# A change to a kernel

A Trainium2 kernel in raw Bass. Each change is traced through the code before it is run; then its result is given, and at the end why.

## The inputs

From the reference program:

~~~python
kernel_name = 'mk_decoder_preln_d2_seqx_r8_2b75ac'
~~~

The reference program's inputs, by name, type and shape:

~~~text
x: float32 [1, 1024, 128]
ctx_1024: float32 [1, 6404, 128]
L0_attn_Wq: float32 [128, 128]
L0_attn_bq: float32 [128]
L0_attn_Wk: float32 [128, 128]
L0_attn_bk: float32 [128]
L0_attn_Wv: float32 [128, 128]
L0_attn_bv: float32 [128]
L0_attn_Wfb: float32 [256, 128]
L0_attn_bfb: float32 [128]
L0_attn_Wo: float32 [128, 128]
L0_attn_bo: float32 [128]
L0_attn_g1: float32 [128]
L0_attn_b1: float32 [128]
L0_attn_g2: float32 [128]
L0_attn_b2: float32 [128]
L0_xattn_Wq: float32 [128, 128]
L0_xattn_bq: float32 [128]
L0_xattn_Wk: float32 [128, 128]
L0_xattn_bk: float32 [128]
L0_xattn_Wv: float32 [128, 128]
L0_xattn_bv: float32 [128]
L0_xattn_gamma: float32 [128]
L0_xattn_beta: float32 [128]
L0_ffn_w_freq_real: float32 [128, 128]
L0_ffn_w_freq_imag: float32 [128, 128]
L0_ffn_bias: float32 [128]
L1_attn_q_proj: float32 [128, 128]
L1_attn_k_proj: float32 [128, 128]
L1_attn_v_proj: float32 [128, 128]
L1_attn_o_proj: float32 [128, 128]
L1_xattn_W: float32 [128, 128]
L1_xattn_b: float32 [128]
L1_ffn_W1: float32 [8, 128, 512]
L1_ffn_b1: float32 [8, 512]
L1_ffn_W2: float32 [8, 512, 128]
L1_ffn_b2: float32 [8, 128]
L1_ffn_gate_W: float32 [128, 8]
L1_ffn_shared_W: float32 [128, 128]
L1_ffn_shared_b: float32 [128]
L1_ffn_gamma: float32 [128]
L1_ffn_beta: float32 [128]
~~~

## The kernel

This version passes the check below. Parts that the changes do not touch are left out, as marked.

~~~python
from contextlib import ExitStack
import concourse.bass as bass
from concourse import mybir
ALU = mybir.AluOpType
ACT = mybir.ActivationFunctionType
AX = mybir.AxisListType
F32 = mybir.dt.float32
F16 = mybir.dt.float16
BF16 = mybir.dt.bfloat16
P = 128
TOKENS = 1024
TT = TOKENS // P
HALF = 512
HT = HALF // P
# ... lines 15 to 17 left out
HEADS, HD = 16, 8
GROUPS = 4
HPG = HEADS // GROUPS
STRIP = 32
EXPERTS, HIDDEN = 8, 512
HC = HIDDEN // P
# ... lines 24 to 33 left out
WSCALE = 64.0
def decoder_kernel(nc, a, out):
    with ExitStack() as ctx:
        def sb(name, shape, dt=F32):
            return ctx.enter_context(nc.sbuf_tensor(name, shape, dt))
        def sem(name):
            return ctx.enter_context(nc.semaphore(name))
        PS = ctx.enter_context(nc.psum_tensor("PS", [P, 8, HALF], F32))
        X = sb("X", [P, TT, P])
        XN = sb("XN", [P, TT, P])
        XT = sb("XT", [P, TOKENS])
        NAT = sb("NAT", [P, TT, P])
        BIG = sb("BIG", [P, (KT + 1) * HALF])
# ... lines 47 to 52 left out
        RM = sb("RM", [P, 2, HALF])
        LS = sb("LS", [P, 2, HALF])
# ... lines 55 to 67 left out
        W = {n: SQUARES[:, k, :] for k, n in enumerate(SQ)}
        COLUMNS = sb("COLUMNS", [P, len(COLS)])
        C = {n: COLUMNS[:, k:k + 1] for k, n in enumerate(COLS)}
# ... lines 71 to 86 left out
        ident = W["ident"]
# ... lines 88 to 94 left out
        def norm_stage(src, dst, eps, scale=1.0, bias=0.0, turn=True, loaded=None, alongside=None):
# ... lines 96 to 100 left out
            with nc.Block() as block:
# ... lines 102 to 124 left out
                def _(pool):
                    for h in range(2):
                        own = slice(h * HT, (h + 1) * HT)
                        pool.wait_ge(s_var, 2 * n + h + 1)
                        pool.tensor_tensor(RS[:, own], VE[:, own], NEGHALF[:, own], ALU.pow).then_inc(s_rstd, 1)
                if alongside is not None:
                    block.sync(alongside)
                if turn:
                    @block.tensor
                    def _(pe):
                        for t in range(TT):
                            pe.wait_ge(s_normed, n * TT + t + 1)
                            pe.transpose(PS[:, t // HT, (t % HT) * P:(t % HT + 1) * P], dst[:, t, :],
                                         ident[:, :]).then_inc(s_turned, 1)
                    @block.scalar
                    def _(act):
                        for h in range(2):
                            act.wait_ge(s_turned, turns * TT + (h + 1) * HT)
                            act.activation(XT[:, h * HALF:(h + 1) * HALF], PS[:, h, :], ACT.Identity,
                                           bias=bias, scale=scale).then_inc(s_xt, 1)
        CN = work(0, KT, P)
# ... lines 146 to 149 left out
            def _(sp):
                sp.dma_start(X[:, :, :], a["x"][0].rearrange("(t p) d -> p t d", p=P)).then_inc(s_x, 16)
                sp.dma_start(SQUARES[:, 0:EARLY, :], a["squares"][:, 0:EARLY, :]).then_inc(s_sq, 16)
                sp.dma_start(CN, ctx_main).then_inc(s_ctx, 16)
                sp.dma_start(VTAIL[:, :], ctx_tail).then_inc(s_ctx, 16)
                sp.dma_start(SQUARES[:, EARLY:, :], a["squares"][:, EARLY:, :]).then_inc(s_late, 16)
                sp.dma_start(BF_ALL[:, :, :], a["bf_squares"]).then_inc(s_mask, 16)
            @block.scalar
            def _(act):
                act.dma_start(COLUMNS[:, :], a["columns"]).then_inc(s_vec, 16)
                act.dma_start(ROWS_ALL[:, :, :].rearrange("p k d -> p (k d)"), a["rows"].partition_broadcast(P)
                              ).then_inc(s_vec, 16)
            @block.gpsimd
            def _(pool):
                pool.memset(NEGHALF[:, :], -0.5).then_inc(s_const, 1)
                pool.memset(ONES[:, :], 1.0).then_inc(s_const, 1)
# ... lines 166 to 185 left out
        with nc.Block() as block:
# ... lines 187 to 209 left out
            def _(pool):
                for v in (LQ, LK, LV):
                    pool.memset(v[:, 0:2], 0.0).then_inc(s_pad, 1)
                    pool.memset(v[:, PADW - 2:PADW], 0.0).then_inc(s_pad, 1)
            @block.scalar
            def _(act):
                for i, (v, b) in enumerate(((LQ, "L0_attn_bq"), (LK, "L0_attn_bk"), (LV, "L0_attn_bv"))):
                    for h in range(2):
                        act.wait_ge(s_lp, 2 * i + h + 1)
                        act.activation(v[:, 2 + h * HALF:2 + (h + 1) * HALF], PS[:, 2 * i + h, :], ACT.Identity,
                                       bias=C[b][:, 0:1]).then_inc(s_lq, 1)
# ... lines 221 to 276 left out
                def _(pe):
                    for t in range(TT):
                        pe.matmul(PS[:, t // HT, (t % HT) * P:(t % HT + 1) * P], XT[:, t * P:(t + 1) * P],
                                  weight, start=True, stop=True).then_inc(s_lin, 1)
# ... lines 281 to 297 left out
                    def _(act):
                        for h in range(2):
                            act.wait_ge(s_linb, 2 * n + h + 1)
                            v = NAT[:, h * HT:(h + 1) * HT, :]
                            act.activation(v, v, ACT.Gelu).then_inc(s_ling, 1)
        linear_stage(W["L0_attn_Wo"][:, :], R["L0_attn_bo"][:, :], True)
        LOTS = (KT + 3) // 4
        with nc.Block() as block:
            @block.tensor
            def _(pe):
                pe.wait_ge(s_ctx, 32)
                for b in range(LOTS):
                    if b >= 4:
                        pe.wait_ge(s_ctx_lo, b - 3)
                    for t in range(4 * b, min(4 * b + 4, KT)):
                        mm = pe.transpose(PS[:, b % 4, (t % 4) * P:(t % 4 + 1) * P], CN[:, t, :], ident[:, :])
                    mm.then_inc(s_ctx_turned, 1)
                pe.transpose(PS[:, 4, 0:TAIL], VTAIL[:, :], ident[0:TAIL, 0:TAIL]).then_inc(s_ctx_turned, 1)
# ... lines 316 to 321 left out
            def _(act):
                for b in range(LOTS + 1):
                    src, cols = part(b)
                    act.wait_ge(s_ctx_turned, b + 1)
                    act.activation(CTH[:, cols], src, ACT.Copy).then_inc(s_ctx_hi, 1)
            @block.vector
            def _(dve):
                for b in range(LOTS + 1):
                    src, cols = part(b)
                    dve.wait_ge(s_ctx_hi, b + 1)
                    dve.tensor_tensor(CTL[:, cols], src, CTH[:, cols], ALU.subtract).then_inc(s_ctx_lo, 1)
# ... lines 333 to 341 left out
        QF = work(KT * HALF - TOKENS, TOKENS)
        CB = sb("CB", [P, TT])
        xc = {"n": 0}
        def query_stage(w_query, query_bias, w_fold, key_bias):
            n = xc["n"]
            with nc.Block() as block:
                @block.tensor
                def _(pe):
                    for h in range(2):
                        pe.matmul(PS[:, h, :], w_query, XT[:, h * HALF:(h + 1) * HALF], start=True,
                                  stop=True).then_inc(s_q, 1)
                    for h in range(2):
                        pe.wait_ge(s_qs, 2 * n + h + 1)
                        pe.matmul(PS[:, 2 + h, :], w_fold, QF[:, h * HALF:(h + 1) * HALF], start=True,
                                  stop=True).then_inc(s_qf, 1)
                    for t in range(TT):
                        mm = pe.matmul(PS[:, 4, t:t + 1], QF[:, t * P:(t + 1) * P], key_bias, start=True, stop=True)
                    mm.then_inc(s_cb, 1)
                @block.scalar
                def _(act):
                    for h in range(2):
                        act.wait_ge(s_q, 2 * n + h + 1)
                        act.activation(QF[:, h * HALF:(h + 1) * HALF], PS[:, h, :], ACT.Identity,
                                       bias=query_bias).then_inc(s_qs, 1)
                    for h in range(2):
                        act.wait_ge(s_qf, 2 * n + h + 1)
                        act.activation(QH[:, h * HALF:(h + 1) * HALF], PS[:, 2 + h, :], ACT.Copy).then_inc(s_qh, 1)
                @block.vector
                def _(dve):
                    for h in range(2):
                        dve.wait_ge(s_qh, 2 * n + h + 1)
                        dve.tensor_tensor(QL[:, h * HALF:(h + 1) * HALF], PS[:, 2 + h, :],
                                          QH[:, h * HALF:(h + 1) * HALF], ALU.subtract).then_inc(s_ql, 1)
                    dve.wait_ge(s_cb, n + 1)
                    dve.tensor_copy(CB[:, :], PS[:, 4, 0:TT]).then_inc(s_cbs, 1)
# ... lines 377 to 383 left out
        def attend_stage(values_of, scores_of):
# ... lines 385 to 397 left out
            def slot(j):
# ... lines 399 to 406 left out
            with nc.Block() as block:
# ... lines 408 to 423 left out
                def _(pe):
# ... lines 425 to 452 left out
                    if v is not None:
# ... lines 454 to 460 left out
                        for k in range(HT):
                            for e in summed:
                                mm = pe.matmul(PS[:, 7, v * HT + k:v * HT + k + 1], LS[:, e, k * P:(k + 1) * P],
                                               ONES[:, 0:1], start=(e == summed[0]), stop=(e == 1))
                        mm.then_inc(s_l, 1)
                    if s is not None:
# ... lines 467 to 470 left out
                        for k in range(HT):
                            mm = pe.transpose(PS[:, 7, k * P:(k + 1) * P], RM[:, 0, k * P:(k + 1) * P], ident[:, :])
# ... lines 473 to 477 left out
                def _(act):
# ... lines 479 to 482 left out
                    def keep(i, u):
# ... lines 484 to 488 left out
                        to = BIG[:, bass.ds(i * (STEP * HALF) + u * HALF, HALF)]
                        act.activation(to, PS[:, u % SCORE_BANKS, :], ACT.Copy).then_inc(s_scc, 1)
# ... lines 491 to 496 left out
                    if v is not None:
                        act.wait_ge(s_sub, vbase + TILES)
                        act.activation(tail_slot, tail_slot, ACT.Exp).then_inc(s_pr, 1)
                    if s is not None:
# ... lines 501 to 506 left out
                        act.activation(tail_slot, PS[0:TAIL, 0, :], ACT.Copy).then_inc(s_scc, 1)
# ... lines 508 to 511 left out
                def _(dve):
                    def shift(i, u):
                        j = i * STEP + u
                        dve.tensor_tensor(slot(j), slot(j), PS[:, 6, :], ALU.subtract).then_inc(s_sub, 1)
                    def add(i, u, first):
# ... lines 517 to 519 left out
                        if first and k == 0:
                            dve.tensor_copy(LS[:, 0, :], slot(j)).then_inc(s_sv, 1)
                        else:
                            dve.wait_ge(s_sv, dbase + i * len(dsums) + k)
                            dve.tensor_tensor(LS[:, 0, :], slot(j), LS[:, 0, :], ALU.add).then_inc(s_sv, 1)
                    def maximum(i, u, first):
# ... lines 526 to 528 left out
                        if first and u < 2:
                            dve.tensor_copy(r, slot(j)).then_inc(s_mx, 1)
                        else:
                            dve.wait_ge(s_mx, sbase + j - 1)
                            dve.tensor_tensor(r, slot(j), r, ALU.max).then_inc(s_mx, 1)
# ... lines 534 to 560 left out
                    if s is not None:
                        dve.wait_ge(s_mt, ns + 1)
                        dve.tensor_reduce(MX[:, :], PS[:, 7, :].rearrange("p (k q) -> p k q", q=P), AX.X,
# ... lines 564 to 570 left out
                        for k in range(HT):
                            dve.tensor_scalar(DG[:, k, :], ident[:, :], MX[:, k:k + 1], None,
# ... lines 573 to 575 left out
                if v is not None:
                    @block.gpsimd
                    def _(pool):
                        def part(i, u, first):
# ... lines 580 to 584 left out
                            if first and k == 0:
                                pool.tensor_copy(LS[:, 1, :], slot(j)).then_inc(s_sp, 1)
                            else:
                                pool.wait_ge(s_sp, pbase + i * len(psums) + k)
                                pool.tensor_tensor(LS[:, 1, :], slot(j), LS[:, 1, :], ALU.add).then_inc(s_sp, 1)
# ... lines 590 to 598 left out
        def mix_stage(w_value, meanwhile=None, loads=None):
            n = xc["n"]
            with nc.Block() as block:
# ... lines 602 to 606 left out
                def _(pe):
                    for t in range(TT):
                        pe.matmul(PS[:, t // HT, (t % HT) * P:(t % HT + 1) * P], OT[:, t * P:(t + 1) * P],
                                  w_value, start=True, stop=True).then_inc(s_on, 1)
                @block.vector
                def _(dve):
                    for t in range(TT):
                        dve.wait_ge(s_on, n * TT + (t // HT + 1) * HT)
                        dve.tensor_scalar(NAT[:, t, :], PS[:, t // HT, (t % HT) * P:(t % HT + 1) * P],
                                          RL[:, t:t + 1], None, ALU.mult).then_inc(s_of, 1)
# ... lines 617 to 625 left out
        KS = work16(8192, PAIRS_ALL, TOKENS)
        VA = work(12288, TT, HEADS, STRIP)
# ... lines 628 to 631 left out
        AT = [AT3[:, g, :] for g in range(GROUPS - 1)] + [OT[:, :]]
# ... lines 633 to 637 left out
        MXP = sb("MXP", [P, HT, HPG, 3], BF16)
        MP = sb("MP", [3 * HPG, HALF], BF16)
        s_cq0, s_ck1, s_cv0 = (sem(n) for n in ("causal_q_cleared", "causal_k_ones", "causal_v_set"))
# ... lines 641 to 649 left out
        norm_stage(X, XN, 1e-5)
# ... lines 651 to 653 left out
        s_ew = sem("elementwise_chain")
        ew = {"n": 0}
        def elementwise_stage(ops):
            with nc.Block() as block:
                @block.vector
                def _(dve):
                    for o, i0, i1, op in ops:
                        if ew["n"]:
                            dve.wait_ge(s_ew, ew["n"])
                        dve.tensor_tensor(o, i0, i1, op).then_inc(s_ew, 1)
                        ew["n"] += 1
        def over_tokens(row):
            return row[:, :].unsqueeze(1).broadcast_to([P, TT, P])
        N3, X3, XN3 = NAT[:, :, :], X[:, :, :], XN[:, :, :]
        elementwise_stage([(N3, N3, over_tokens(R["L0_xattn_bv"]), ALU.add), (N3, N3, XN3, ALU.add)])
        norm_stage(NAT, NAT, 1e-5, turn=False)
        elementwise_stage([(N3, N3, over_tokens(R["L0_xattn_gamma"]), ALU.mult),
                           (N3, N3, over_tokens(R["L0_xattn_beta"]), ALU.add), (X3, X3, N3, ALU.add)])
        s_fa, s_fac, s_fm, s_fmc = (sem(n) for n in ("mix_parts", "mix_parts_copied", "mix_matrix", "mix_matrix_copied"))
        with nc.Block() as block:
            block.gpsimd(clear_queries)
            @block.tensor
            def _(pe):
                pe.matmul(PS[:, 0, 0:P], W["wr"][:, :], W["cos"][:, :], start=True, stop=False)
                pe.matmul(PS[:, 0, 0:P], W["wi"][:, :], W["sin"][:, :], start=False, stop=True).then_inc(s_fa, 1)
                pe.matmul(PS[:, 1, 0:P], W["wi"][:, :], W["cos"][:, :], start=True, stop=False)
                pe.matmul(PS[:, 1, 0:P], W["wr"][:, :], W["nsin"][:, :], start=False, stop=True).then_inc(s_fa, 1)
                pe.wait_ge(s_fac, 2)
                pe.matmul(PS[:, 2, 0:P], AMT[:, 0, :], W["cos"][:, :], start=True, stop=False)
                pe.matmul(PS[:, 2, 0:P], AMT[:, 1, :], W["nsin"][:, :], start=False, stop=True).then_inc(s_fm, 1)
            @block.scalar
            def _(act):
                for k in range(2):
                    act.wait_ge(s_fa, k + 1)
                    act.activation(AMT[:, k, :], PS[:, k, 0:P], ACT.Copy).then_inc(s_fac, 1)
                act.wait_ge(s_fm, 1)
                act.activation(MIX[:, :], PS[:, 2, 0:P], ACT.Copy, scale=1.0 / P).then_inc(s_fmc, 1)
        norm_stage(X, XN, 1e-5)
        linear_stage(MIX[:, :], R["L0_ffn_bias"][:, :], False, lambda pool: ones_in_keys(pool, 0))
        norm_stage(X, XN, 1e-5)
        s_cp, s_ch, s_cr1, s_cm, s_cl, s_cv, s_cst, s_cst2 = (sem(n) for n in (
            "causal_projected", "causal_high", "causal_rest", "causal_middle", "causal_low", "causal_values",
            "causal_stacked", "causal_keys_high_stacked"))
        with nc.Block() as block:
# ... lines 698 to 711 left out
            def _(pool):
                ones_in_keys(pool, 1)
                stack(pool, KS, KP, 1, (0, 2, 4), ((s_ch, 4),), s_cst2)
            @block.tensor
            def _(pe):
                for u in range(4):
                    w = W["wqc_t"] if u < 2 else W["wkc_t"]
                    pe.matmul(PS[:, u, :], w[:, :], XT[:, (u % 2) * HALF:(u % 2 + 1) * HALF], start=True,
                              stop=True).then_inc(s_cp, 1)
                for t in range(TT):
                    pe.matmul(PS[:, 4 + t // HT, (t % HT) * P:(t % HT + 1) * P], XT[:, t * P:(t + 1) * P],
                              W["wvc_t"][:, :], start=True, stop=True).then_inc(s_cp, 1)
            def parts(u):
                cols = slice((u % 2) * HALF, (u % 2 + 1) * HALF)
                return [(QP if u < 2 else KP)[:, k, cols] for k in range(3)]
            @block.scalar
            def _(act):
                for u in range(4):
                    act.wait_ge(s_cp, u + 1)
                    act.activation(parts(u)[0], PS[:, u, :], ACT.Copy).then_inc(s_ch, 1)
                for u in range(4):
                    act.wait_ge(s_cr1, u + 1)
                    act.activation(parts(u)[1], RST[:, u % 2, :], ACT.Copy).then_inc(s_cm, 1)
                stack(act, KS, KP, 1, (1, 5, 3), ((s_ch, 4), (s_cm, 4), (s_cl, 4)), s_cst)
            @block.vector
            def _(dve):
# ... lines 738 to 742 left out
                def low(u):
# ... lines 744 to 747 left out
                low(0)
                rest(2)
                low(1)
                rest(3)
                low(2)
                low(3)
# ... lines 754 to 760 left out
            def _(sp):
                stack(sp, QS, QP, 0, (0, 1, 3, 2, 5, 4), ((s_ch, 2), (s_cm, 2), (s_cl, 2)), s_cst)
        s_c1, s_c1m, s_c1j, s_c1k, s_c1n, s_c1q = (sem(n) for n in (
            "causal_rows", "causal_rows_used", "causal_row_max_joined", "causal_max_rest", "causal_max_part",
            "causal_q_with_max"))
        s_c2, s_c2e, s_c2v, s_c2a = (sem(n) for n in ("causal_scores", "causal_probs", "causal_mixed", "causal_mix_kept"))
        SHORT_AT_END = 2
        LOT = ([(g, 0) for g in range(GROUPS - SHORT_AT_END)] + [(g, 1) for g in range(GROUPS)]
# ... lines 769 to 791 left out
        def plan():
# ... lines 793 to 795 left out
            for n in range(N2):
                quota = 0.0
                for lot in range(LOTS):
                    steps = START2[lot] - 2 - n
                    if turn_at[lot] > done:
                        need = sum(item_work(i) for i in ITEMS[done:turn_at[lot]])
                        mine = columns(LOT[STEPS2[n][0]][1], STEPS2[n][1])[1]
                        span = sum(columns(LOT[STEPS2[m][0]][1], STEPS2[m][1])[1] for m in range(n, n + max(steps, 1)))
                        quota = max(quota, need * mine / span)
# ... lines 805 to 813 left out
        AHEAD, WITH_STEP = plan()
        BANK = [((4, 5, 7, 0, 1, 2, 3)[j % 7] if j < AHEAD else (4, 5, 7)[j % 3]) for j in range(len(ITEMS))]
        USER_BEFORE = [max([m for m in range(j) if BANK[m] == BANK[j]], default=None) for j in range(len(ITEMS))]
        with nc.Block() as block:
            @block.tensor
            def _(pe):
                def pass1(j):
# ... lines 821 to 823 left out
                    if item[0] == "turn":
                        pe.wait_ge(s_c1n, 3 * (item[1] + 1))
                        for t in range(HT):
                            mm = pe.matmul(PS[0:3 * HPG, b, t * P:(t + 1) * P],
                                           MXP[:, t, :, :].rearrange("p i k -> p (i k)"), IDB[:, :],
                                           start=True, stop=True)
                        mm.then_inc(s_c1, 1)
# ... lines 831 to 839 left out
                def scores(n, pair):
# ... lines 841 to 851 left out
                    for a in range(2):
                        mm = pe.matmul(PS[:, b + a, 0:width], KS[:, 2 * g + pair, k * P:(k + 1) * P],
                                       QS[:, g * HPG + 2 * pair + a, h * HALF + first:(h + 1) * HALF],
                                       start=not diagonal, stop=True, skip_group_check=True)
                    mm.then_inc(s_c2, 1)
                def values(n):
# ... lines 858 to 863 left out
                    for i in range(HPG):
                        mm = pe.matmul(PS[STRIP * i:STRIP * (i + 1), 6, first:HALF], VA[:, k, g * HPG + i, :],
                                       PB[:, n % 3, i, 0:width], start=(k == 0),
                                       stop=(k == (h + 1) * HT - 1), skip_group_check=True)
                    mm.then_inc(s_c2v, 1)
# ... lines 869 to 873 left out
                for n in range(N2):
# ... lines 875 to 877 left out
                    mine = WITH_STEP[n]
                    scores(n, 0)
                    for j in mine[:len(mine) // 2]:
                        pass1(j)
                    scores(n, 1)
                    for j in mine[len(mine) // 2:]:
# ... lines 884 to 888 left out
            def _(act):
                def keep(lot):
                    g, h = LOT[lot]
                    act.wait_ge(s_c2v, END2[lot])
                    act.activation(AT[g][:, h * HALF:(h + 1) * HALF], PS[:, 6, :], ACT.Copy).then_inc(s_c2a, 1)
                for n in range(N2):
                    lot, k = STEPS2[n]
                    first, width = columns(LOT[lot][1], k)
                    for pair in range(2):
# ... lines 898 to 900 left out
                        act.activation(PB[:, n % 3, 2 * pair:2 * pair + 2, 0:width],
                                       PS[:, 2 * pair:2 * pair + 2, 0:width], ACT.Exp,
                                       scale=float(HD) ** -0.5).then_inc(s_c2e, 1)
# ... lines 904 to 907 left out
            def _(dve):
# ... lines 909 to 914 left out
                for j, item in enumerate(ITEMS):
# ... lines 916 to 925 left out
                    dve.tensor_reduce(MXC[:, lot, t % HT, i:i + 1, c], PS[:, BANK[j], 0:row_width(t, c)], AX.X,
                                      ALU.max).then_inc(s_c1m, 1)
            @block.gpsimd
            def _(pool):
                for lot, (g, h) in enumerate(LOT):
                    high, middle, low = (MXP[:, :, :, k] for k in range(3))
# ... lines 932 to 941 left out
                    pool.tensor_copy(high, MXN[:, :, :]).then_inc(s_c1n, 1)
                    pool.wait_ge(s_c1n, 3 * lot + 1)
                    pool.tensor_tensor(MXN[:, :, :], MXN[:, :, :], high, ALU.subtract).then_inc(s_c1k, 1)
# ... lines 945 to 949 left out
                    pool.tensor_copy(low, MXN[:, :, :]).then_inc(s_c1n, 1)
# ... lines 951 to 953 left out
            def _(sp):
                for lot, (g, h) in enumerate(LOT):
                    sp.wait_ge(s_c1m, ITEMS.index(("turn", lot)) + 1)
                    if lot >= 1:
                        sp.wait_ge(s_c1q, 16 * HPG * lot)
                    for i in range(HPG):
                        row = HROWS * (i % 2) + MAXROW
                        sp.dma_start(QS[row:row + 3, g * HPG + i, h * HALF:(h + 1) * HALF],
                                     MP[3 * i:3 * (i + 1), :]).then_inc(s_c1q, 16)
        s_ct1, s_cr, s_ca, s_ct2, s_ca2, s_co, s_cx = (sem(n) for n in (
# ... lines 964 to 968 left out
        with nc.Block() as block:
            @block.tensor
            def _(pe):
                for t in range(TT):
                    if t >= 4:
                        pe.wait_ge(s_ca, t - 3)
                    for g in range(GROUPS):
                        mm = pe.transpose(PS[:, t % 4, g * P:(g + 1) * P], AT[g][:, t * P:(t + 1) * P], ident[:, :])
                    mm.then_inc(s_ct1, 1)
                for t in range(TT):
                    pe.wait_ge(s_ca, t + 1)
                    pe.transpose(PS[:, 4 + t // HT, (t % HT) * P:(t % HT + 1) * P], AN[:, t, :],
                                 ident[:, :]).then_inc(s_ct2, 1)
# ... lines 982 to 986 left out
            def _(act):
                for h in range(2):
                    act.wait_ge(s_ct2, (h + 1) * HT)
                    act.activation(ANT[:, h * HALF:(h + 1) * HALF], PS[:, 4 + h, :], ACT.Copy).then_inc(s_ca2, 1)
            @block.vector
            def _(dve):
# ... lines 993 to 1000 left out
                for h in range(2):
                    dve.wait_ge(s_co, (h + 1) * HT)
                    v = X[:, h * HT:(h + 1) * HT, :]
                    dve.tensor_tensor(v, PS[:, 6 + h, :].rearrange("p (t d) -> p t d", d=P), v, ALU.add).then_inc(s_cx, 1)
        ACC = work(0, TT, P)
        HID = work(1024, 2, HC, HALF)
        RAW = work(5120, 2, 2, HIDDEN)
        B1 = work(7168, EXPERTS * HC)
        B1S = work(7208, 2, HC)
        B2 = work(7232, P)
        GW = work(7360, EXPERTS)
        LG = work(7424, TT, EXPERTS)
        G1 = work(7488, TT, EXPERTS, EXPERTS)
        G2 = work(8000, TT, EXPERTS, EXPERTS)
        LOW = work(8512, EXPERTS, EXPERTS)
        RK = work(8576, TT, EXPERTS)
        S8 = work(8640, TT)
        CMB = work(8704, TT, EXPERTS)
        CMT = work(8768, TOKENS)
        def half_words(at, n):
            return BIG[:, at:at + n // 2].bitcast(F16)
        XH, XL = half_words(9792, TOKENS), half_words(10304, TOKENS)
        WH, WL = (half_words(at, 4 * HIDDEN).rearrange("p (s w h) -> p s w h", s=2, w=2) for at in (10816, 11840))
        HH, HL = (half_words(at, 2 * HC * HALF).rearrange("p (h c q) -> p h c q", h=2, c=HC) for at in (12864, 14912))
        s_wa, s_wb, s_ws, s_wh, s_wl, s_xh, s_xl = (sem(n) for n in (
            "expert_weights_a", "expert_weights_b", "expert_weights_scaled", "expert_weights_high",
            "expert_weights_low", "expert_x_high", "expert_x_low"))
        FACTORS = sb("FACTORS", [P, 2])
        def load_expert(sp, e, k):
            s = s_wa if k == 0 else s_wb
            sp.dma_start(RAW[:, k, 0, :], a["L1_ffn_W1"][bass.ds(e, 1), :, :].rearrange("e d h -> d (e h)")
                         ).then_inc(s, 16)
            sp.dma_start(RAW[:, k, 1, :].rearrange("p (c d) -> p c d", d=P),
                         a["L1_ffn_W2"][bass.ds(e, 1), :, :].rearrange("e (c p) d -> p (e c) d", p=P)
                         ).then_inc(s, 16)
        def split_expert(pool, i, k):
            e = i * 2 + k
            def by(k):
                return FACTORS[:, k:k + 1].unsqueeze(2).broadcast_to([P, 2, HIDDEN])
            raw, high, low = RAW[:, k, :, :], WH[:, k, :, :], WL[:, k, :, :]
            pool.wait_ge(s_wa if k == 0 else s_wb, 32 * i + 32)
            pool.tensor_tensor(raw, raw, by(1), ALU.mult).then_inc(s_ws, 1)
            pool.wait_ge(s_ws, e + 1)
            pool.tensor_tensor(high, raw, by(0), ALU.mult).then_inc(s_wh, 1)
            pool.wait_ge(s_wh, e + 1)
            pool.tensor_tensor(low, raw, high, ALU.subtract).then_inc(s_wl, 1)
        s_fs, s_sb, s_gw, s_b1, s_gl, s_gc, s_ge, s_ct, s_ctc, s_sg, s_b2 = (sem(n) for n in (
            "factors_set", "shared_biased", "gate_loaded", "hidden_biases_loaded", "gate_logits", "gate_chain", "gate_exp", "combine_turned", "combine_kept",
            "shared_gelu", "bias_mixed"))
        def load_gate_and_first(sp):
            sp.dma_start(GW, a["L1_ffn_gate_W"]).then_inc(s_gw, 16)
            sp.dma_start(LOW.rearrange("p a b -> p (a b)"), a["lower"].partition_broadcast(P)).then_inc(s_gw, 16)
            sp.dma_start(B2[0:EXPERTS, :], a["L1_ffn_b2"]).then_inc(s_gw, 16)
            load_expert(sp, 0, 0)
            sp.dma_start(B1, a["b1_cols"]).then_inc(s_b1, 16)
            load_expert(sp, 1, 1)
        norm_stage(X, XN, 1e-5)
        query_stage(W["w1x_t"][:, :], C["L1_xattn_b"][:, 0:1], W["L1_xattn_W"][:, :], C["L1_xattn_b"][:, 0:1])
        attend()
# ... lines 1060 to 1089 stand in the diff
                    half = slice(h * HALF, (h + 1) * HALF)
# ... lines 1091 to 1104 stand in the diff
                dve.tensor_reduce(S8, LG, AX.X, ALU.add).then_inc(s_gc, 1)
                dve.wait_ge(s_gc, 3)
                dve.reciprocal(S8, S8).then_inc(s_gc, 1)
                dve.wait_ge(s_gc, 4)
                dve.tensor_tensor(LG, LG, across(S8), ALU.mult).then_inc(s_gc, 1)
                dve.wait_ge(s_gc, 5)
                mine = LG.unsqueeze(3).broadcast_to([P, TT, EXPERTS, EXPERTS])
                other = LG.unsqueeze(2).broadcast_to([P, TT, EXPERTS, EXPERTS])
                dve.tensor_tensor(G1, other, mine, ALU.is_gt).then_inc(s_gc, 1)
                dve.tensor_tensor(G2, other, mine, ALU.is_equal).then_inc(s_gc, 1)
                dve.wait_ge(s_gc, 7)
                dve.wait_ge(s_gw, 48)
                dve.tensor_tensor(G2, G2, LOW.unsqueeze(1).broadcast_to([P, TT, EXPERTS, EXPERTS]),
                                  ALU.mult).then_inc(s_gc, 1)
                dve.wait_ge(s_gc, 8)
                dve.tensor_tensor(G1, G1, G2, ALU.add).then_inc(s_gc, 1)
                dve.wait_ge(s_gc, 9)
                dve.tensor_reduce(RK, G1, AX.X, ALU.add).then_inc(s_gc, 1)
                dve.wait_ge(s_gc, 10)
                dve.scalar_tensor_tensor(out=CMB, in0=RK, scalar=1.5, in1=LG, op0=ALU.is_lt,
                                         op1=ALU.mult).then_inc(s_gc, 1)
                dve.wait_ge(s_gc, 11)
                dve.tensor_reduce(S8, CMB, AX.X, ALU.add).then_inc(s_gc, 1)
                dve.wait_ge(s_gc, 12)
# ... lines 1129 to 1236 stand in the diff
                    dve.scalar_tensor_tensor(out=ACC.rearrange("p t d -> p (t d)").rearrange("p (h q) -> p h q", h=2),
                                             in0=NAT[:, :, :].rearrange("p t d -> p (t d)").rearrange(
                                                 "p (h q) -> p h q", h=2),
                                             scalar=0.5, in1=PS[:, 6:8, :], op0=ALU.mult, op1=ALU.add).then_inc(s_ai, 1)
                    dve.wait_ge(s_ai, 1)
                    dve.wait_ge(s_ctc, 2)
                def low(i, k):
                    h = k % 2
                    for c in range(HC):
                        dve.wait_ge(s_hh, (i * UPP + k) * HC + c + 1)
                        dve.tensor_tensor(HL[:, h, c, :], HID[:, h, c, :], HH[:, h, c, :],
                                          ALU.subtract).then_inc(s_hl, 1)
                def accumulate(i, k):
                    slot, h = k // 2, k % 2
                    dve.wait_ge(s_y, (i * UPP + k + 1) * HT)
                    for t in range(HT):
                        v = ACC[:, h * HT + t, :]
                        dve.scalar_tensor_tensor(out=v, in0=PS[:, 4 + k % 2, t * P:(t + 1) * P],
                                                 scalar=CMB[:, h * HT + t, bass.ds(i * 2 + slot, 1)], in1=v,
                                                 op0=ALU.mult, op1=ALU.add).then_inc(s_acc, 1)
                def step(i, first):
                    for k in range(UPP):
                        low(i, k)
                        if first and k == 0:
                            start_accumulator()
                        if k > 0:
                            accumulate(i, k - 1)
                        elif not first:
# ... lines 1265 to 1271 stand in the diff
                    step(i, False)
                accumulate(PAIRS - 1, UPP - 1)
        norm_stage(ACC, NAT, 1e-5, turn=False)
        elementwise_stage([(N3, N3, over_tokens(R["L1_ffn_gamma"]), ALU.mult),
                           (N3, N3, over_tokens(R["L1_ffn_beta"]), ALU.add), (X3, X3, N3, ALU.add)])
        with nc.Block() as block:
            @block.sync
            def _(sp):
                sp.dma_start(out[0].rearrange("(t p) d -> p t d", p=P), X[:, :, :]).then_inc(s_out, 16)
                sp.wait_ge(s_out, 16)
def kernel(**inputs):
    import ml_dtypes
    import numpy as np
    import concourse.bacc as bacc
    from concourse.bass_utils import run_bass_kernel_spmd
    f = {k: np.ascontiguousarray(v) for k, v in inputs.items()}
    bf16 = ml_dtypes.bfloat16
    f["xwk_t"] = f["L0_xattn_Wk"].T
    f["w1x_t"] = f["L1_xattn_W"].T
    for name, w in (("wqc_t", "L1_attn_q_proj"), ("wkc_t", "L1_attn_k_proj")):
        f[name] = f[w].reshape(HEADS // 2, 2, HD, P).transpose(1, 2, 0, 3).reshape(P, P).T
    f["wvc_t"] = f["L1_attn_v_proj"].T
    f["woc_t"] = f["L1_attn_o_proj"].T
    f["b1_cols"] = f["L1_ffn_b1"].reshape(EXPERTS * HC, P).T
    k = np.arange(P)
    turn = 2.0 * np.pi * (np.outer(k, k) % P) / P
    f["ident"] = np.eye(P, dtype=np.float32)
    f["cos"] = np.cos(turn).astype(np.float32)
    f["sin"] = np.sin(turn).astype(np.float32)
    f["nsin"] = -f["sin"]
    f["blocks"] = np.kron(np.eye(HEADS), np.ones((HD, HD))).astype(np.float32)
# ... lines 1303 to 1309 left out
    e = np.arange(EXPERTS)
# ... lines 1311 to 1323 left out
~~~

## The check

Each version is built for the chip and then run in the instruction-level simulator with its race detector on. The run must end, and the outputs must be finite and agree with the reference within bounds. A version can fail by a data race, a semaphore race, a deadlock, NaN or inf, wrong values, a read of memory that it has not written, or a refusal by the build. The simulator fills memory that was never written with NaN and refuses most reads of bytes that still belong to an earlier tile.

## Change 1, to the kernel above

~~~diff
--- before.py
+++ after.py
@@ -1060,30 +1060,125 @@
         mix_stage(ident[:, :], loads=load_gate_and_first)
         elementwise_stage([(X3, X3, N3, ALU.add)])
         norm_stage(X, XN, 1e-5)
+        s_ai, s_bc, s_h, s_hg, s_hh, s_hl, s_y, s_acc = (sem(n) for n in (
+            "accumulator_started", "expert_biases_set", "expert_hidden", "expert_gelu",
+            "expert_gelu_high", "expert_gelu_low", "expert_out", "expert_added"))
+        PAIRS = EXPERTS // 2
+        UPP = 4
         with nc.Block() as block:
+            @block.sync
+            def _(sp):
+                with sp.Fori(1, PAIRS) as i:
+                    for k in range(2):
+                        sp.wait_ge(s_wl, i * 2 + k - 1)
+                        load_expert(sp, i * 2 + k, k)
             @block.gpsimd
             def _(pool):
                 pool.memset(FACTORS[:, 0:1], 1.0).then_inc(s_fs, 1)
                 pool.memset(FACTORS[:, 1:2], WSCALE).then_inc(s_fs, 1)
                 pool.wait_ge(s_fs, 2)
                 split_expert(pool, 0, 0)
+                split_expert(pool, 0, 1)
+                with pool.Fori(1, PAIRS) as i:
+                    for k in range(2):
+                        pool.wait_ge(s_y, HT * (UPP * (i - 1) + 2 * k + 2))
+                        split_expert(pool, i, k)
             @block.tensor
             def _(pe):
+                def mix_biases():
+                    pe.wait_ge(s_gc, 14)
+                    for t in range(TT):
+                        mm = pe.transpose(PS[0:EXPERTS, 6 + t // HT, (t % HT) * P:(t % HT + 1) * P], CMB[:, t, :],
+                                          ident[:, :])
+                    mm.then_inc(s_ct, 1)
+                    pe.wait_ge(s_ctc, 1)
+                    for t in range(TT):
+                        mm = pe.matmul(PS[:, 6 + t // HT, (t % HT) * P:(t % HT + 1) * P],
+                                       CMT[0:EXPERTS, t * P:(t + 1) * P], B2[0:EXPERTS, :], start=True, stop=True)
+                    mm.then_inc(s_b2, 1)
+                def product(o, high, low, rhs_high, rhs_low, start, stop):
+                    pe.matmul(o, high, rhs_high, start=start, stop=False)
+                    pe.matmul(o, high, rhs_low, start=False, stop=False)
+                    return pe.matmul(o, low, rhs_high, start=False, stop=stop)
+                def hidden(i, k, first):
+                    slot, h = k // 2, k % 2
+                    half = slice(h * HALF, (h + 1) * HALF)
+                    if h == 0:
+                        pe.wait_ge(s_wl, i * 2 + slot + 1)
+                    for c in range(HC):
+                        if not (first and k == 0):
+                            pe.wait_ge(s_hh, (i * UPP + k - 1) * HC + c + 1)
+                        cols = slice(c * P, (c + 1) * P)
+                        product(PS[:, c, :], WH[:, slot, 0, cols], WL[:, slot, 0, cols], XH[:, half], XL[:, half],
+                                True, True).then_inc(s_h, 1)
+                def output(i, k, early):
+                    slot, h = k // 2, k % 2
+                    pe.wait_ge(s_hl, (i * UPP + k + 1) * HC)
+                    if not early:
+                        pe.wait_ge(s_acc, (i * UPP + k - 1) * HT)
+                    else:
+                        pe.wait_ge(s_sb, 1)
+                    for t in range(HT):
+                        for c in range(HC):
+                            cols, mine = slice(c * P, (c + 1) * P), slice(t * P, (t + 1) * P)
+                            mm = product(PS[:, 4 + k % 2, mine], HH[:, h, c, mine], HL[:, h, c, mine],
+                                         WH[:, slot, 1, cols], WL[:, slot, 1, cols], c == 0, c == HC - 1)
+                        mm.then_inc(s_y, 1)
+                def step(i, first):
+                    for k in range(UPP):
+                        hidden(i, k, first)
+                        if first and k == 0:
+                            mix_biases()
+                        if k > 0:
+                            output(i, k - 1, first and k - 1 < 2)
+                        elif not first:
+                            output(i - 1, UPP - 1, False)
                 pe.wait_ge(s_gw, 48)
                 for t in range(TT):
-                    mm = pe.matmul(PS[:, 0, t * EXPERTS:(t + 1) * EXPERTS], XT[:, t * P:(t + 1) * P], GW,
+                    mm = pe.matmul(PS[:, 7, t * EXPERTS:(t + 1) * EXPERTS], XT[:, t * P:(t + 1) * P], GW,
                                    start=True, stop=True)
                 mm.then_inc(s_gl, 1)
                 for t in range(TT):
-                    mm = pe.matmul(PS[:, 1 + t // HT, (t % HT) * P:(t % HT + 1) * P], XT[:, t * P:(t + 1) * P],
+                    mm = pe.matmul(PS[:, 4 + t // HT, (t % HT) * P:(t % HT + 1) * P], XT[:, t * P:(t + 1) * P],
                                    W["L1_ffn_shared_W"][:, :], start=True, stop=True)
                 mm.then_inc(s_gl, 1)
+                pe.wait_ge(s_xh, 2)
+                pe.wait_ge(s_xl, 2)
+                step(0, True)
+                with pe.Fori(1, PAIRS) as i:
+                    step(i, False)
+                output(PAIRS - 1, UPP - 1, False)
+            @block.scalar
+            def _(act):
+                def step(i, first):
+                    for k in range(UPP):
+                        slot, h = k // 2, k % 2
+                        if h == 0:
+                            act.activation(B1S[:, slot, :], B1[:, bass.ds(i * (2 * HC) + slot * HC, HC)],
+                                           ACT.Copy).then_inc(s_bc, 1)
+                            act.wait_ge(s_bc, i * 2 + slot + 1)
+                        if not (first and k < 2):
+                            act.wait_ge(s_y, (i * UPP + k - 1) * HT)
+                        for c in range(HC):
+                            act.wait_ge(s_h, (i * UPP + k) * HC + c + 1)
+                            bias = B1S[:, slot, c:c + 1]
+                            act.activation(HID[:, h, c, :], PS[:, c, :], ACT.Gelu, bias=bias,
+                                           scale=1.0 / WSCALE).then_inc(s_hg, 1)
+                            act.activation(HH[:, h, c, :], PS[:, c, :], ACT.Gelu, bias=bias,
+                                           scale=1.0 / WSCALE).then_inc(s_hh, 1)
+                for h in range(2):
+                    half = slice(h * HALF, (h + 1) * HALF)
+                    act.activation(XH[:, half], XT[:, half], ACT.Copy).then_inc(s_xh, 1)
+                act.wait_ge(s_gc, 2)
+                act.activation(LG, LG, ACT.Exp).then_inc(s_ge, 1)
+                act.wait_ge(s_sb, 1)
+                act.activation(NAT[:, :, :], NAT[:, :, :], ACT.Gelu).then_inc(s_sg, 1)
+                act.wait_ge(s_b1, 16)
+                step(0, True)
+                with act.Fori(1, PAIRS) as i:
+                    step(i, False)
             @block.vector
             def _(dve):
-                steps = [0]
-                def chained(instruction):
-                    instruction.then_inc(s_gc, 1)
-                    steps[0] += 1
                 def across(v):
                     return v.unsqueeze(2).broadcast_to([P, TT, EXPERTS])
                 for h in range(2):
@@ -1091,14 +1186,14 @@
                     dve.wait_ge(s_xh, h + 1)
                     dve.tensor_tensor(XL[:, half], XT[:, half], XH[:, half], ALU.subtract).then_inc(s_xl, 1)
                 dve.wait_ge(s_gl, 1)
-                dve.tensor_reduce(S8, PS[:, 0, 0:TT * EXPERTS].rearrange("p (t e) -> p t e", e=EXPERTS), AX.X,
+                dve.tensor_reduce(S8, PS[:, 7, 0:TT * EXPERTS].rearrange("p (t e) -> p t e", e=EXPERTS), AX.X,
                                   ALU.max).then_inc(s_gc, 1)
                 dve.wait_ge(s_gc, 1)
-                dve.tensor_tensor(LG, PS[:, 0, 0:TT * EXPERTS].rearrange("p (t e) -> p t e", e=EXPERTS),
+                dve.tensor_tensor(LG, PS[:, 7, 0:TT * EXPERTS].rearrange("p (t e) -> p t e", e=EXPERTS),
                                   across(S8), ALU.subtract).then_inc(s_gc, 1)
                 dve.wait_ge(s_gl, 2)
                 dve.tensor_tensor(NAT[:, :, :].rearrange("p (h t) d -> p h t d", h=2),
-                                  PS[:, 1:3, :].rearrange("p h (t d) -> p h t d", d=P),
+                                  PS[:, 4:6, :].rearrange("p h (t d) -> p h t d", d=P),
                                   R["L1_ffn_shared_b"][:, :].unsqueeze(1).unsqueeze(1).broadcast_to([P, 2, HT, P]),
                                   ALU.add).then_inc(s_sb, 1)
                 dve.wait_ge(s_ge, 1)
@@ -1129,108 +1224,6 @@
                 dve.reciprocal(S8, S8).then_inc(s_gc, 1)
                 dve.wait_ge(s_gc, 13)
                 dve.tensor_tensor(CMB, CMB, across(S8), ALU.mult).then_inc(s_gc, 1)
-            @block.scalar
-            def _(act):
-                for h in range(2):
-                    half = slice(h * HALF, (h + 1) * HALF)
-                    act.activation(XH[:, half], XT[:, half], ACT.Copy).then_inc(s_xh, 1)
-                act.wait_ge(s_gc, 2)
-                act.activation(LG, LG, ACT.Exp).then_inc(s_ge, 1)
-                act.wait_ge(s_sb, 1)
-                act.activation(NAT[:, :, :], NAT[:, :, :], ACT.Gelu).then_inc(s_sg, 1)
-        s_ai, s_bc, s_h, s_hg, s_hh, s_hl, s_y, s_acc = (sem(n) for n in (
-            "accumulator_started", "expert_biases_set", "expert_hidden", "expert_gelu", "expert_gelu_high", "expert_gelu_low", "expert_out", "expert_added"))
-        PAIRS = EXPERTS // 2
-        UPP = 4
-        with nc.Block() as block:
-            @block.sync
-            def _(sp):
-                with sp.Fori(1, PAIRS) as i:
-                    for k in range(2):
-                        sp.wait_ge(s_wl, i * 2 + k - 1)
-                        load_expert(sp, i * 2 + k, k)
-            @block.gpsimd
-            def _(pool):
-                split_expert(pool, 0, 1)
-                with pool.Fori(1, PAIRS) as i:
-                    for k in range(2):
-                        pool.wait_ge(s_y, HT * (UPP * (i - 1) + 2 * k + 2))
-                        split_expert(pool, i, k)
-            @block.tensor
-            def _(pe):
-                def product(o, high, low, rhs_high, rhs_low, start, stop):
-                    pe.matmul(o, high, rhs_high, start=start, stop=False)
-                    pe.matmul(o, high, rhs_low, start=False, stop=False)
-                    return pe.matmul(o, low, rhs_high, start=False, stop=stop)
-                def hidden(i, k, first):
-                    slot, h = k // 2, k % 2
-                    half = slice(h * HALF, (h + 1) * HALF)
-                    if h == 0:
-                        pe.wait_ge(s_wl, i * 2 + slot + 1)
-                    for c in range(HC):
-                        if not (first and k == 0):
-                            pe.wait_ge(s_hh, (i * UPP + k - 1) * HC + c + 1)
-                        cols = slice(c * P, (c + 1) * P)
-                        product(PS[:, c, :], WH[:, slot, 0, cols], WL[:, slot, 0, cols], XH[:, half], XL[:, half],
-                                True, True).then_inc(s_h, 1)
-                def output(i, k, early):
-                    slot, h = k // 2, k % 2
-                    pe.wait_ge(s_hl, (i * UPP + k + 1) * HC)
-                    if not early:
-                        pe.wait_ge(s_acc, (i * UPP + k - 1) * HT)
-                    for t in range(HT):
-                        for c in range(HC):
-                            cols, mine = slice(c * P, (c + 1) * P), slice(t * P, (t + 1) * P)
-                            mm = product(PS[:, 4 + k % 2, mine], HH[:, h, c, mine], HL[:, h, c, mine],
-                                         WH[:, slot, 1, cols], WL[:, slot, 1, cols], c == 0, c == HC - 1)
-                        mm.then_inc(s_y, 1)
-                def mix_biases():
-                    for t in range(TT):
-                        mm = pe.transpose(PS[0:EXPERTS, 4 + t // HT, (t % HT) * P:(t % HT + 1) * P], CMB[:, t, :],
-                                          ident[:, :])
-                    mm.then_inc(s_ct, 1)
-                    pe.wait_ge(s_ctc, 1)
-                    for t in range(TT):
-                        mm = pe.matmul(PS[:, 6 + t // HT, (t % HT) * P:(t % HT + 1) * P],
-                                       CMT[0:EXPERTS, t * P:(t + 1) * P], B2[0:EXPERTS, :], start=True, stop=True)
-                    mm.then_inc(s_b2, 1)
-                def step(i, first):
-                    for k in range(UPP):
-                        hidden(i, k, first)
-                        if first and k == 0:
-                            mix_biases()
-                        if k > 0:
-                            output(i, k - 1, first and k - 1 < 2)
-                        elif not first:
-                            output(i - 1, UPP - 1, False)
-                step(0, True)
-                with pe.Fori(1, PAIRS) as i:
-                    step(i, False)
-                output(PAIRS - 1, UPP - 1, False)
-            @block.scalar
-            def _(act):
-                def step(i, first):
-                    for k in range(UPP):
-                        slot, h = k // 2, k % 2
-                        if h == 0:
-                            act.activation(B1S[:, slot, :], B1[:, bass.ds(i * (2 * HC) + slot * HC, HC)],
-                                           ACT.Copy).then_inc(s_bc, 1)
-                            act.wait_ge(s_bc, i * 2 + slot + 1)
-                        if not (first and k < 2):
-                            act.wait_ge(s_y, (i * UPP + k - 1) * HT)
-                        for c in range(HC):
-                            act.wait_ge(s_h, (i * UPP + k) * HC + c + 1)
-                            bias = B1S[:, slot, c:c + 1]
-                            act.activation(HID[:, h, c, :], PS[:, c, :], ACT.Gelu, bias=bias,
-                                           scale=1.0 / WSCALE).then_inc(s_hg, 1)
-                            act.activation(HH[:, h, c, :], PS[:, c, :], ACT.Gelu, bias=bias,
-                                           scale=1.0 / WSCALE).then_inc(s_hh, 1)
-                act.wait_ge(s_b1, 16)
-                step(0, True)
-                with act.Fori(1, PAIRS) as i:
-                    step(i, False)
-            @block.vector
-            def _(dve):
                 def start_accumulator():
                     dve.wait_ge(s_sg, 1)
                     dve.wait_ge(s_b2, 1)
@@ -1265,7 +1258,7 @@
                             accumulate(i - 1, UPP - 1)
                 dve.wait_ge(s_ct, 1)
                 dve.tensor_copy(CMT[0:EXPERTS, :].rearrange("p (h q) -> p h q", h=2),
-                                PS[0:EXPERTS, 4:6, :]).then_inc(s_ctc, 1)
+                                PS[0:EXPERTS, 6:8, :]).then_inc(s_ctc, 1)
                 dve.tensor_scalar(CMB, CMB, 1.0 / WSCALE, None, ALU.mult).then_inc(s_ctc, 1)
                 step(0, True)
                 with dve.Fori(1, PAIRS) as i:
~~~

### Trace

1. The diff, hunk by hunk.
   - Hunk 1a: the eight expert semaphores, `PAIRS` and `UPP` move above one block that now holds both gate and expert work.
   - Hunk 1b: the sync loop `load_expert` and the pool loop move in. Pool issues `split_expert(pool, 0, 1)` right after `(0, 0)`. Touched: `RAW`, `WH`, `WL`, `s_wl`, `s_y`.
   - Hunk 1c: on the tensor engine `mix_biases` gains `wait_ge(s_gc, 14)` and transposes into banks 6 and 7 instead of 4 and 5. `output` gains `wait_ge(s_sb, 1)` when early. Logits move from bank 0 to bank 7, the shared product from banks 1 and 2 to 4 and 5. Waits on `s_xh` and `s_xl` at 2 precede `step(0, True)`.
   - Hunk 1d: the scalar expert `step` follows the gate's scalar work. `steps` and `chained` go.
   - Hunk 2: vector reads of logits and shared product follow to bank 7 and `PS[:, 4:6, :]`.
   - Hunk 3: the second block's opening goes, and with it the barrier.
   - Hunk 4: the `CMT` copy reads `PS[0:EXPERTS, 6:8, :]`.

2. Names and moved semaphores. The printed gate lines call `.then_inc(s_gc, 1)` directly and none calls `chained`. The names `step`, `low` and `accumulate` do not clash with a name used later in the vector function; `mine` and `half` are not read by them. The semaphores are the same eight, so the count does not grow.

3. What did the removed barrier order? It ordered: `WH[:, 0]` before `hidden`; `XH` and `XL` before `hidden`; `CMB` before the transposes; shared-product reads before `output` writes bank 4; logit reads before bank 0 is rewritten; gelu of `NAT` before the accumulator; `LG` and its neighbours before `HID` if they overlap. Each is taken below.

4. Weights and inputs. `hidden(0, 0, True)` waits `s_wl >= 1`, which is the last of the three pool instructions for expert 0; each of the earlier two is waited on by pool through `s_ws` and `s_wh`. For slot 1, `hidden(0, 2)` waits `s_wl >= 2`. `XH` and `XL` need both halves, and the waits at 2 cover them. Closed by `pe.wait_ge(s_xl, 2)` and its pair.

5. Is `s_gc` able to reach 14, and only at the `CMB` normalisation? Counting: maximum 1, subtract 2, sum 3, reciprocal 4, multiply 5, `G1` 6, `G2` 7, `G2 * LOW` 8, add 9, `RK` 10, `CMB` 11, sum 12, reciprocal 13, `CMB` multiply 14. Exactly 14, all on the vector engine, so the transposes read a finished `CMB`.

6. Does `CMB` get scaled while the transposes read it? Vector waits `s_ct >= 1`, incremented by the last of eight transposes. The Trainium skill's tensor page states that matmuls start and complete in program order, so all eight have read. The scale's own read of step 14's result is ordered through the same chain: `s_gc` 14, PE, `s_ct`.

7. Bank 7. Logits are written first, with `s_gl` 1 after the last. Vector reads them for `s_gc` 1 and 2. PE next writes bank 7 in `mix_biases` after `s_gc >= 14`. The copy to `CMT` reads banks 6 and 7 after `s_ct`, then the bias matmuls write them after `s_ctc >= 1`. The accumulator start reads them after `s_b2 >= 1`. Nothing writes banks 6 or 7 afterwards, since `output` uses `4 + k % 2`. No pair is open.

8. Banks 4 and 5. The shared product writes both, `s_gl` 2 after the last; vector reads `PS[:, 4:6, :]` and increments `s_sb`. `output(0, 0)` writes bank 4 and `output(0, 1)` bank 5; both are early and wait `s_sb >= 1`. `output(0, 2)` waits `s_acc >= (0 + 2 - 1) * 4 = 4`, meaning unit 0 is drained from bank 4. `output(0, 3)` called at i = 1 waits 8. The last, `output(3, 3)`, waits (12 + 2) * 4 = 56, units 0 to 13; unit 13 is the previous user of bank 5. Holds at both ends.

9. Banks 0 to 3. The gate no longer uses them. `hidden(0, 0)` writes them without a PSUM wait; the preceding block is `norm_stage`, whose scalar reads of banks 0 and 1 end with it. `hidden(0, 1)` for chunk c waits `s_hh >= c + 1`, after both scalar reads of bank c.

10. Shared SBUF. Per-partition words: `ACC` 0–1024, `HID` 1024–5120, `RAW` 5120–7168, `B1` from 7168, `B2` 7232–7360, `GW`, `LG` 7424, `G1` 7488–8000, `G2` 8000–8512, `LOW`, `RK`, `S8`, `CMB` 8704, `CMT` 8768–9792, `XH` 9792, `XL` 10304–10816, `WH`, `WL` to 12864, `HH`, `HL` to 16960. Gate and expert buffers are disjoint. The body of `work` is left out, so the list rests on its offsets meaning words of `BIG`. `B2` arrives under `s_gw` 48, which PE waits for before all its work.

11. `RAW` refill. Sync at i = 1, k = 0 waits `s_wl >= 1`, k = 1 waits 2; at i = 3, k = 1 it waits 6, so expert 5 has been split before expert 7 loads into slot 1. Pool at i = 1, k = 0 waits `s_y >= 8`: units 0 and 1 output, slot 0 weights unused. At i = 3, k = 1 it waits 4 * 12 = 48, units 0 to 11. Could a new load satisfy an old `s_wa` wait? Sync starts it only after `s_wl`, which follows that wait.

12. `NAT`. Vector writes it (`s_sb`), scalar gelu waits for it and raises `s_sg`, and `start_accumulator` waits `s_sg >= 1`. `HID` and `HH` at unit k >= 2 are rewritten only after `s_y >= (k - 1) * 4`, whose output waited on `s_hl`. Unit 0 and 1 have no earlier user.

13. Deadlock? PE order: logits, shared product, `hidden(0, 0)`, `mix_biases`, `hidden(0, 1)`, `output(0, 0)`. Vector: `XL`, gate chain, `s_ct`, copy, `low(0, 0)`, `start_accumulator`. Scalar: `XH`, exp at `s_gc` 2, gelu at `s_sb`, then `step`. `mix_biases` needs the vector chain, which needs exp, `s_gl` and `s_gw`, none of which needs `hidden`. `low(0, 0)` needs `s_hh`, which needs `s_h` from `hidden(0, 0)`, already issued. `hidden(0, 1)` needs scalar only. `s_b2` is raised ahead of it. No cycle; pool runs on its DMA loads alone until `s_y`.

14. `s_ctc` has two increments, copy then scale, both from the vector queue, which the Trainium skill calls strict FIFO; PE's wait at 1 is met by the copy.

15. Weighing. Every order that the barrier gave and that is still needed is held by a wait with a matching count. The riskiest new access is the first `output` writing bank 4 over the shared product, closed by `pe.wait_ge(s_sb, 1)`; next is bank 7, closed by `pe.wait_ge(s_gc, 14)`. The remaining doubt is the unprinted `work`. The forecast is that the version passes.

Verdict before the run: it passes the check (chance of passing: 88 in 100).

### Result

The version passed the check.

## Why change 1 passed

A near version failed with a data race:

~~~text
RaceCondition: Single-core race (core 0)
READ(BIG) without proper synchronization with prior op WRITE(BIG) which is Activation instruction #590, but this READ is only synchronized with Activation instructions through #589.
Prior Instruction I-9194 : ACT Activation out=[dt.float16@BIG_set+19584:[[52224, 128], [1, 512]]] in=[dt.float32@XT_set:[[1024, 128], [1, 512]], 0, 1, 0] func=ActivationFunctionType.Copy  update:S[expert_x_high]++1
[cut]
~~~

From that version to this one:

~~~diff
--- before.py
+++ after.py
@@ -1062,5 +1062,6 @@
         norm_stage(X, XN, 1e-5)
         s_ai, s_bc, s_h, s_hg, s_hh, s_hl, s_y, s_acc = (sem(n) for n in (
-            "accumulator_started", "expert_biases_set", "expert_hidden", "expert_gelu", "expert_gelu_high", "expert_gelu_low", "expert_out", "expert_added"))
+            "accumulator_started", "expert_biases_set", "expert_hidden", "expert_gelu",
+            "expert_gelu_high", "expert_gelu_low", "expert_out", "expert_added"))
         PAIRS = EXPERTS // 2
         UPP = 4
@@ -1142,4 +1143,6 @@
                                    W["L1_ffn_shared_W"][:, :], start=True, stop=True)
                 mm.then_inc(s_gl, 1)
+                pe.wait_ge(s_xh, 2)
+                pe.wait_ge(s_xl, 2)
                 step(0, True)
                 with pe.Fori(1, PAIRS) as i:
@@ -1177,8 +1180,4 @@
             @block.vector
             def _(dve):
-                steps = [0]
-                def chained(instruction):
-                    instruction.then_inc(s_gc, 1)
-                    steps[0] += 1
                 def across(v):
                     return v.unsqueeze(2).broadcast_to([P, TT, EXPERTS])
~~~

Merging the blocks removed the boundary between scalar's `act.activation(XH[:, half], XT[:, half], ACT.Copy)`, vector's `XL` subtraction and PE's `hidden(0, 0, True)`. That call's `product` streams `XH[:, half]` and `XL[:, half]`. Its own waits cover only the weights, `pe.wait_ge(s_wl, i * 2 + slot + 1)`; for the first unit the `s_hh` wait is skipped.

`pe.wait_ge(s_xh, 2)` and `pe.wait_ge(s_xl, 2)` before `step(0, True)` close both reads.

The near version lacks exactly these two lines. Its message names Activation #590 (I-9194), writing float16 at `BIG` offset 19584 and raising `expert_x_high`. Offset 19584 is 2 * 9792, the first half of `XH`. The read is synchronised only through #589. The message does not name the reader; it is likely a matmul of `hidden(0, 0)`, since vector's read waits on `s_xh`. The other differing hunks rewrap a list of names and drop an unused helper.

The rule comes from the message: a read must be synchronised with the prior write. The Trainium skill's architecture page agrees that engines run in parallel and synchronise only through semaphores. A race on `XL` alone is not run.

The moved PSUM banks hold by `pe.wait_ge(s_gc, 14)` and then `pe.wait_ge(s_ctc, 1)` for banks 6 and 7 and `pe.wait_ge(s_sb, 1)` for banks 4 and 5.

On a chip. No chip run of this version is shown, and a pass in the simulator leaves that open.

The trace in hindsight. The forecast was right. Step 4 decided it: it closes the `XH` and `XL` reads with the two waits whose absence made the near version race. Steps 7 and 8 close the reused banks.

Step 3 is false where it says the removed barrier ordered "shared-product reads before `output` writes bank 4". Before the change the shared product lay in banks 1 and 2, which `hidden` rewrote, and bank 4 was first written by the transposes of `mix_biases`. Step 8 treats the new banks correctly.

Step 10 rested on the unprinted body of `work`; the pass shows no harmful overlap in the simulator. The message's offset 19584 fits `XH` at word 9792, but `half_words` slices `BIG` directly, so it does not bear on `work`. Step 15 ranked bank 4 as the riskiest access, while the near run shows the `XH` read failing.

When two blocks are merged so that one engine's first compute follows another engine's preparation, list each operand that the removed boundary ordered, here `XH` and `XL` among others, and find the wait on its last write before the first read, and for a reused PSUM bank the wait on its last read before the next write.
